# A change to a kernel

A Trainium2 kernel in raw Bass. Each change is traced through the code before it is run; then its result is given, and at the end why.

## The inputs

From the reference program:

~~~python
kernel_name = 'mk_flamingo_gated_d1_seqx_r4_1c35ac'
~~~

The reference program's inputs, by name, type and shape:

~~~text
x: float32 [32, 128, 512]
ctx_2048: float32 [32, 128, 512]
g_xattn: float32 [1]
g_ffn: float32 [1]
L0_xattn_Wq: float32 [512, 128]
L0_xattn_Wkv: float32 [1024, 128]
L0_xattn_Wout: float32 [128, 512]
L0_xattn_bout: float32 [128]
L0_ffn_w_gate: float32 [2048, 512]
L0_ffn_w_up: float32 [2048, 512]
L0_ffn_w_down: float32 [512, 2048]
~~~

## The kernel

This version passes the check below. Parts that the changes do not touch are left out, as marked.

~~~python
import concourse.bass as bass
from concourse import mybir
from contextlib import ExitStack
# ... lines 4 to 9 stand in the diff
def gated_cross_attention_and_bitlinear_ffn(
    nc, x, ctx, g_xattn, g_ffn, WqT, WkvT, WoutT, bout, w_gateT, w_upT, w_downT, hadamard, eye, y
):
    B, C, N = x.shape
    HID = WqT.shape[1]
    D = 64
    H = HID // D
    NP = H // 2
    NT = N // 128
    FF = w_gateT.shape[1]
    FC = FF // 128
    FS = FF // 512
    LN_EPS = 1e-5
    Q_EPS = 1e-5
# ... lines 24 to 26 left out
    with cm:
        def sb(name, shape, dt):
            return cm.enter_context(nc.sbuf_tensor(name, shape, dt))
        def pb(name, shape, dt):
            return cm.enter_context(nc.psum_tensor(name, shape, dt))
        def sem(name):
            return cm.enter_context(nc.semaphore(name))
        eye32 = sb("eye32", [128, 128], F32)
        eye16 = sb("eye16", [128, 128], F16)
        had16 = sb("had16", [128, 128], F16)
        ones32 = sb("ones32", [128, 128], F32)
        wqkv_hi = sb("wqkv_hi", [C, 3 * HID], F16)
# ... lines 39 to 56 stand in the diff
        a_mv = sb("a_mv", [128, 2], F32)
        a_rs = sb("a_rs", [128, 2], F32)
        xn = sb("xn", [128, N], F32)
# ... lines 60 to 73 stand in the diff
        xb = sb("xb", [128, N], F32)
        y1 = sb("y1", [128, N], F32)
        c_stat = sb("c_stat", [128, 6], F32)
        c_mv = sb("c_mv", [128, 2], F32)
# ... lines 78 to 83 left out
        th = sb("th", [128, 2, 512], F32)
        hb = sb("hb", [128, 2, FF], F32)
        hT = sb("hT", [128, 2, FF], F16)
        hq = hb[:, 0, 0:FF // 2].bitcast(F16)
        hqT = hT[:, 0, :].bitcast(BF16).rearrange("p (a t) -> p a t", a=FC)
        yo = z[:, 1, :]
        psA = pb("psA", [128, 2, 512], F32)
        psS = pb("psS", [128, 2, 512], F32)
# ... lines 92 to 117 stand in the diff
        o_free = sem("o_free")
        xb_done = sem("xb_done")
        c_chain = sem("c_chain")
# ... lines 121 to 126 left out
        xq_scale = sem("xq_scale")
        th_done = sem("th_done")
        fly_v, fly_p = sem("fly_v"), sem("fly_p")
        f2_max = sem("f2_max")
# ... lines 131 to 137 stand in the diff
        for h in range(H):
            O_ORDER.append(("pv", h))
            if h % 2 == 0 and h:
                O_ORDER.append(("oT", h // 2 - 1))
        O_ORDER += [("oT", NP - 1), ("out", 0)]
        O_USES = len(O_ORDER)
# ... lines 144 to 150 left out
        C_USES = len(C_ORDER)
# ... lines 152 to 155 left out
        FLY = 4
        def at(eng, s, per, n, k):
            v = n * per + k
            if isinstance(v, int):
                if v > 0:
                    eng.wait_ge(s, v)
                return
            eng.wait_ge(s, v)
        def before(u, uses):
            return (0, u - 2) if u >= 2 else (-1, max(v for v in range(uses) if v % 2 == u % 2))
        def o_use(name, i):
            return O_ORDER.index((name, i))
        def c_use(name, i):
            return C_ORDER.index((name, i))
        def c_free_count(u):
            if u == C_USES - 1:
                return y_done, 1, 1
# ... lines 173 to 231 stand in the diff
            o = hb[:, 1 - s % 2, :].rearrange("p (g two w) -> p g two w", two=2, w=w)
            return a, o
        def butterfly_waits(eng, n, s):
            if s == 0:
                at(eng, c_free_v, C_FREES_V, n, c_free_count(c_use("up", FS - 1))[2])
                at(eng, hq_done, 1, n, 0)
# ... lines 238 to 276 stand in the diff
                    heads = slice(4 * g + odd, 4 * g + odd + 3, 2)
                    own = slice(D * odd, D * odd + D)
                    for part, dst in ((2, k1[0:D, heads, :]), (3, k1[D:2 * D, heads, :]), (0, q1[0:D, heads, :]),
# ... lines 280 to 293 stand in the diff
            G = nc.gpsimd
            G.memset(minus_half[:], -0.5).then_inc(half_done, 1)
            G.memset(ln_eps[:], LN_EPS).then_inc(half_done, 1)
            pool.wait_ge(half_done, 2)
            def a_norm(n, par, _):
                at(pool, a_chain, A_CHAIN, n, 2)
                G.tensor_tensor(a_rs[:, 0:1], a_mv[:, 1:2], ln_eps[:], ALU.add).then_inc(a_var, 1)
# ... lines 301 to 307 stand in the diff
                G.tensor_tensor(c_hl[:, 1, :], ct[:], c_hl[:, 0, :], ALU.subtract).then_inc(a_lo, 1)
            def b_xb(n, par, _):
                at(pool, o_free, O_USES, n, 0)
                at(pool, x_in, 16, n, 16)
                G.tensor_tensor(xb[:], xt[:, par, :], bo[:, 1:2].to_broadcast([128, N]), ALU.add).then_inc(xb_done, 1)
            def c_norm(n, par, _):
                at(pool, c_chain, C_CHAIN, n, 2)
                G.tensor_tensor(c_rs[:, 0:1], c_mv[:, 1:2], ln_eps[:], ALU.add).then_inc(c_var, 1)
                at(pool, c_var, 1, n, 1)
                G.tensor_tensor(c_rs[:, 1:2], c_rs[:, 0:1], minus_half[:], ALU.pow).then_inc(c_rstd, 1)
                at(pool, c_chain, C_CHAIN, n, 3)
                at(pool, out_done, 16, n, 0)
                for stage in range(2):
# ... lines 321 to 325 left out
                    G.tensor_tensor(o[:, :, 0, :], a[:, :, 0, :], a[:, :, 1, :], ALU.add).then_inc(z_chain, 1)
                    G.tensor_tensor(o[:, :, 1, :], a[:, :, 0, :], a[:, :, 1, :], ALU.subtract).then_inc(z_chain, 1)
            def c_fly(n, par, s):
# ... lines 329 to 336 stand in the diff
            V.memset(ones32[:], 1.0).then_inc(ones_done, 1)
# ... lines 338 to 355 stand in the diff
            link(V.tensor_copy(wo_hi, wo_in))
# ... lines 357 to 383 stand in the diff
                at(dve, a_chain, A_CHAIN, n, 1)
                V.memset(idle[:], 0.0)
                V.bn_aggr(a_mv[:], a_stat[:]).then_inc(a_chain, 1)
                at(dve, a_rstd, 1, n, 1)
# ... lines 388 to 415 stand in the diff
                    return
                u = o_use("pv", h)
                at(dve, o_filled, O_USES, n, u + 1)
                o = psO[:, u % 2, 0:NT * (D + 1)].rearrange("p (t d) -> p t d", t=NT)
                at(dve, o_free, O_USES, n, u)
                V.reciprocal(rsum[:].unsqueeze(2), o[:, :, D:D + 1]).then_inc(o_rsum, 1)
# ... lines 422 to 424 left out
                V.tensor_tensor(O[:, :, h * D:(h + 1) * D], o[:, :, 0:D],
                                rsum[:].unsqueeze(2).to_broadcast([128, NT, D]), ALU.mult).then_inc(o_free, 1)
            def b_oT(n, par, p):
                at(dve, o_hi, NP, n, p + 1)
                V.tensor_tensor(OT[:, 1, p, :], psO[:, o_use("oT", p) % 2, :], OT[:, 0, p, :],
                                ALU.subtract).then_inc(o_free, 1)
            def b_out(n, par, _):
# ... lines 432 to 487 left out
                V.tensor_tensor(hT[:, 1, fl], psC[:, c_use("hT", q) % 2, :], hT[:, 0, fl],
                                ALU.subtract).then_inc(c_free_v, 1)
            def c_had2(n, par, q):
                at(dve, c_free_a, C_FREES_A, n, c_free_count(c_use("had2", q))[2])
                V.tensor_reduce(cs[:, 8 + q:9 + q], hb[:, 1, 512 * q:512 * q + 512], AX.X, ALU.max,
                                apply_absolute_value=True).then_inc(f2_max, 1)
            def c_hq(n, par, _):
                at(dve, f2_max, FS, n, FS)
                V.tensor_reduce(cs[:, 0:1], cs[:, 8:8 + FS], AX.X, ALU.max).then_inc(c_chain, 1)
                at(dve, c_chain, C_CHAIN, n, 9)
                V.tensor_scalar(cs[:, 1:2], cs[:, 0:1], 128.0 ** -0.5, Q_EPS, ALU.mult, ALU.max).then_inc(c_chain, 1)
                at(dve, c_chain, C_CHAIN, n, 10)
                V.reciprocal(cs[:, 2:3], cs[:, 1:2]).then_inc(c_chain, 1)
                V.tensor_scalar(cs[:, 7:8], cs[:, 1:2], ws[:, 7:8], None, ALU.mult).then_inc(c_chain, 1)
                at(dve, c_chain, C_CHAIN, n, 12)
                V.tensor_scalar(cs[:, 3:4], cs[:, 2:3], 127.0, 128.0 ** -0.5, ALU.mult, ALU.mult).then_inc(c_chain, 1)
                at(dve, c_chain, C_CHAIN, n, 13)
                at(dve, c_filled, C_USES, n, 0)
                V.tensor_scalar(hq, hb[:, 1, :], cs[:, 3:4], MAGIC, ALU.mult, ALU.add).then_inc(hq_done, 1)
            def c_hqT(n, par, q):
                u = c_use("hqT", q)
                at(dve, c_filled, C_USES, n, u + 1)
                V.tensor_scalar(hqT[:, 4 * q:4 * q + 4, :].rearrange("p a t -> p (a t)"),
                                psC[:, u % 2, 0:256].bitcast(F16), MAGIC, None, ALU.subtract).then_inc(c_free_v, 1)
            def c_down(n, par, _):
                at(dve, c_filled, C_USES, n, C_USES)
# ... lines 514 to 520 stand in the diff
        def _(act):
            S = nc.scalar
# ... lines 523 to 549 stand in the diff
                at(act, o_filled, O_USES, n, 0)
                S.copy(OT[:, 0, p, :], psO[:, u % 2, :]).then_inc(o_hi, 1)
            def c_zT(n, par, _):
                at(act, c_filled, C_USES, n, c_use("zT", 0) + 1)
                S.copy(zT[:, 0, :], psC[:, c_use("zT", 0) % 2, :]).then_inc(c_hi, 1)
            def c_had(n, par, _):
# ... lines 556 to 558 left out
            def c_gu(n, par, s):
# ... lines 560 to 562 left out
                S.activation(th[:, 0, :], psC[:, g % 2, :], ACT.Tanh, scale=cs[:, 4:5]).then_inc(th_done, 1)
            def c_hT(n, par, q):
                u = c_use("hT", q)
                at(act, c_filled, C_USES, n, u + 1)
                S.copy(hT[:, 0, 512 * q:512 * q + 512], psC[:, u % 2, :]).then_inc(c_hi, 1)
            def c_had2(n, par, q):
# ... lines 569 to 575 stand in the diff
            mm = nc.tensor.matmul
            def split(out, a_hi, a_lo, b_hi, b_lo, first=True, last=True):
                mm(out, a_hi, b_hi, start=first, stop=False)
# ... lines 579 to 629 stand in the diff
            def b_s(n, par, hj):
                h, jt = hj
                use = h * NT + jt
                if jt == 0 and h % 4 == 0:
                    at(pe, heads_in[h // 4], 16 * 12, n, 16 * 12)
                    at(pe, max_in[h // 4], 16, n, 16)
                off, u = before(use, S_USES)
                at(pe, p_done, S_USES, n, off * S_USES + u + 1)
                keys = slice(128 * jt, 128 * jt + 128)
                mm(psS[:, use % 2, :], k1[:, h, keys], q1[:, h, :], start=True, stop=False)
                mm(psS[:, use % 2, :], k2[:, h, keys], q2[:, h, :], start=False, stop=True).then_inc(s_filled, 1)
            def b_pv(n, par, hi):
                h, it = hi
                use = o_use("pv", h)
# ... lines 644 to 655 stand in the diff
                use = o_use("oT", p)
                off, u = before(use, O_USES)
                at(pe, o_free, O_USES, n, max(u, o_use("pv", 2 * p + 1)) + 1)
                for it in range(NT):
                    last = nc.tensor.transpose(psO[:, use % 2, 128 * it:128 * it + 128],
                                               O[:, it, 128 * p:128 * p + 128], eye32[:])
                last.then_inc(o_filled, 1)
            def b_out(n, par, _):
                use = o_use("out", 0)
                at(pe, o_free, O_USES, n, use)
                for p in range(NP):
                    last = split(psO[:, use % 2, :], wout_hi[:, p, :], wout_lo[:, p, :], OT[:, 0, p, :],
                                 OT[:, 1, p, :], p == 0, p == NP - 1)
                last.then_inc(o_filled, 1)
            def c_bank(n, name, i):
                use = c_use(name, i)
                off, u = before(use, C_USES)
# ... lines 673 to 675 left out
            def c_zT(n, par, _):
                out = c_bank(n, "zT", 0)
                at(pe, z_chain, 4, n, 4)
                for b in range(NT):
                    last = nc.tensor.transpose(out[:, 128 * b:128 * b + 128], z[:, 0, 128 * b:128 * b + 128], eye32[:])
                last.then_inc(c_filled, 1)
# ... lines 682 to 684 left out
            def c_had(n, par, _):
                out = c_bank(n, "had", 0)
                at(pe, c_free_v, C_FREES_V, n, 1)
                for b in range(NT):
                    last = hadamard128(out[:, 128 * b:128 * b + 128], zT, 128 * b)
                last.then_inc(c_filled, 1)
            def c_xqT(n, par, _):
                out = c_bank(n, "xqT", 0)
                at(pe, c_free_a, C_FREES_A, n, 1)
                for b in range(NT):
                    last = nc.tensor.transpose(out[:, 64 * b:64 * b + 64].bitcast(F16), xq[:, 128 * b:128 * b + 128],
                                               eye16[:])
                last.then_inc(c_filled, 1)
            def c_gu(n, par, s):
                if s == 0:
                    at(pe, c_free_v, C_FREES_V, n, c_free_count(c_use("xqT", 0))[2])
                for name, w in (("gate", wg_t), ("up", wu_t)):
                    out = c_bank(n, name, s)
                    for b in range(NT):
                        last = mm(out, xqT[:, b, :], w[:, b, 512 * s:512 * s + 512], start=b == 0, stop=b == NT - 1)
                    last.then_inc(c_filled, 1)
            def c_hT(n, par, q):
                out = c_bank(n, "hT", q)
                if q == 0:
                    at(pe, fly_v, FLY, n, FLY)
                    at(pe, fly_p, FLY, n, FLY)
                for b in range(4):
                    last = nc.tensor.transpose(out[:, 128 * b:128 * b + 128],
                                               hb[:, 0, 512 * q + 128 * b:512 * q + 128 * b + 128], eye32[:])
                last.then_inc(c_filled, 1)
            def c_had2(n, par, q):
                out = c_bank(n, "had2", q)
                at(pe, c_free_v, C_FREES_V, n, c_free_count(c_use("hT", q))[2])
                for b in range(4):
                    last = hadamard128(out[:, 128 * b:128 * b + 128], hT, 512 * q + 128 * b)
                last.then_inc(c_filled, 1)
            def c_hqT(n, par, q):
                out = c_bank(n, "hqT", q)
                at(pe, hq_done, 1, n, 1)
                for b in range(4):
                    last = nc.tensor.transpose(out[:, 64 * b:64 * b + 64].bitcast(F16),
                                               hq[:, 512 * q + 128 * b:512 * q + 128 * b + 128], eye16[:])
                last.then_inc(c_filled, 1)
            def c_down(n, par, _):
                out = c_bank(n, "down", 0)
                at(pe, c_free_v, C_FREES_V, n, c_free_count(c_use("hqT", FS - 1))[2])
# ... lines 731 to 737 stand in the diff
           L0_ffn_w_gate, L0_ffn_w_up, L0_ffn_w_down):
    import numpy as np
    import concourse.bacc as bacc
# ... lines 741 to 758 left out
~~~

## The check

Each version is built for the chip and then run in the instruction-level simulator with its race detector on. The run must end, and the outputs must be finite and agree with the reference within bounds. A version can fail by a data race, a semaphore race, a deadlock, NaN or inf, wrong values, a read of memory that it has not written, or a refusal by the build. The simulator fills memory that was never written with NaN and refuses most reads of bytes that still belong to an earlier tile.

## Change 1, to the kernel above

~~~diff
--- before.py
+++ after.py
@@ -4,6 +4,7 @@
 F32 = mybir.dt.float32
 F16 = mybir.dt.float16
 BF16 = mybir.dt.bfloat16
+F8 = mybir.dt.float8e4
 ALU = mybir.AluOpType
 ACT = mybir.ActivationFunctionType
 AX = mybir.AxisListType
@@ -39,18 +40,20 @@
         wqkv_lo = sb("wqkv_lo", [C, 3 * HID], F16)
         wout_hi = sb("wout_hi", [128, NP, C], F16)
         wout_lo = sb("wout_lo", [128, NP, C], F16)
-        wg_t = sb("wg_t", [128, NT, FF], BF16)
-        wu_t = sb("wu_t", [128, NT, FF], BF16)
-        wd_t = sb("wd_t", [128, FC, N], BF16)
+        wg_t = sb("wg_t", [128, NT, FF], F8)
+        wu_t = sb("wu_t", [128, NT, FF], F8)
+        wd_t = sb("wd_t", [128, FC, N], F8)
         gates = sb("gates", [128, 2], F32)
         tg = sb("tg", [128, 2], F32)
         bo = sb("bo", [128, 2], F32)
         ws = sb("ws", [128, 16], F32)
+        w_abs_sum = sb("w_abs_sum", [128, 4], F32)
         minus_half = sb("minus_half", [128, 1], F32)
         ln_eps = sb("ln_eps", [128, 1], F32)
         idle = sb("idle", [128, 1], F32)
         shift = sb("shift", [128, 1], F32)
         magic = sb("magic", [128, 1], F32)
+        w_seen = sb("w_seen", [128, 1], F32)
         xt = sb("xt", [128, 2, N], F32)
         ct = sb("ct", [128, N], F32)
         a_stat = sb("a_stat", [128, 6], F32)
@@ -60,14 +63,16 @@
         x_hl = sb("x_hl", [128, 2, N], F16)
         c_hl = sb("c_hl", [128, 2, N], F16)
         qk = sb("qk", [128, 4, NP, N], F16)
-        vt = sb("vt", [128, 2, NT, H, D + 1], F32)
+        v_hi = sb("v_hi", [128, 2, NT, H, D + 1], F16)
+        v_lo = sb("v_lo", [128, 2, NT, H, D], F16)
         neg_max = sb("neg_max", [128, H, NT], F16)
         max_row = sb("max_row", [4 * NT, 2, 128], F16)
         k1 = sb("k1", [128, H, N], F16)
         q1 = sb("q1", [128, H, N], F16)
         k2 = sb("k2", [D + 1, H, N], F16)
         q2 = sb("q2", [D + 1, H, N], F16)
-        P = sb("P", [128, 2, NT, N], F32)
+        P = sb("P", [128, 2, 2 * N], F32)
+        P_hl = sb("P_hl", [128, 2, 2, NT, N], F16)
         rsum = sb("rsum", [128, NT], F32)
         O = sb("O", [128, NT, HID], F32)
         OT = sb("OT", [128, 2, NP, N], F16)
@@ -92,26 +97,24 @@
         psO = pb("psO", [128, 2, 512], F32)
         psC = pb("psC", [128, 2, 512], F32)
         consts_in, attn_w_in = sem("consts_in"), sem("attn_w_in")
-        ffn_w_in = [sem("ffn_w_in_0"), sem("ffn_w_in_1")]
         had_copied = sem("had_copied")
         attn_w_split = sem("attn_w_split")
-        ternary_done = sem("ternary_done")
+        raw_in = [sem("raw_in_0"), sem("raw_in_1"), sem("raw_in_2")]
+        raw_free, abs_done, ternary_done = sem("raw_free"), sem("abs_done"), sem("ternary_done")
         w_chain = sem("w_chain")
         w_rowsum, w_sum = sem("w_rowsum"), sem("w_sum")
-        ones_done, tanh_done, w_ready, half_done = sem("ones_done"), sem("tanh_done"), sem("w_ready"), sem("half_done")
+        ones_done, tb_done, tanh_done, w_ready, half_done = sem("ones_done"), sem("tb_done"), sem("tanh_done"), sem("w_ready"), sem("half_done")
         x_in, ctx_in, out_done = sem("x_in"), sem("ctx_in"), sem("out_done")
         a_chain = sem("a_chain")
         a_var, a_rstd = sem("a_var"), sem("a_rstd")
         a_hi, a_lo = sem("a_hi"), sem("a_lo")
         a_filled = sem("a_filled")
         a_split_hi = sem("a_split_hi")
-        a_split = sem("a_split")
-        a_vcopy = sem("a_vcopy")
-        a_max_done = sem("a_max_done")
-        max_row_done = sem("max_row_done")
+        a_free = sem("a_free")
         heads_in, max_in = [sem("heads_in_0"), sem("heads_in_1")], [sem("max_in_0"), sem("max_in_1")]
         s_filled = sem("s_filled")
         p_done = sem("p_done")
+        p_hi, p_lo = sem("p_hi"), sem("p_lo")
         o_filled = sem("o_filled")
         o_rsum = sem("o_rsum")
         o_hi = sem("o_hi")
@@ -131,7 +134,15 @@
         hq_scale, hq_done = sem("hq_scale"), sem("hq_done")
         y_done = sem("y_done")
         sync_passed = sem("sync_passed")
-        A_USES = 3 * NT + H * NT + 2
+        A_ORDER = [("q", 0), ("k", 0)]
+        for p in range(NP):
+            between = {1: [("v", p)], 3: [("q", p + 1)], 5: [("k", p + 1)]} if p < NP - 1 else {1: [("v", p)]}
+            for i in range(2 * NT):
+                A_ORDER += [("max", 2 * NT * p + i)] + between.get(i, [])
+            if p == NP // 2:
+                A_ORDER.insert(len(A_ORDER) - 7, ("row", 0))
+        A_ORDER += [("row", 1)]
+        A_USES = len(A_ORDER)
         S_USES = H * NT
         HALF = H * NT // 2
         O_ORDER = []
@@ -173,59 +184,70 @@
             mine = C_ORDER[u][0] in SCALAR_FREES
             count = sum((name in SCALAR_FREES) == mine for name, _ in C_ORDER[:u + 1])
             return (c_free_a, C_FREES_A, count) if mine else (c_free_v, C_FREES_V, count)
-        def max_use(i):
-            return 3 * NT + i + (1 if i >= HALF + SM_LEAD else 0)
+        def a_use(name, i):
+            return A_ORDER.index((name, i))
+        LAST_PROJECTION = max(u for u, (name, _) in enumerate(A_ORDER) if name in "qkv")
         def max_head(i):
             return 2 * (i // (2 * NT)) + i % 2
         def max_tile(i):
             return i // 2 % NT
-        SM_LEAD = 2
-        ROW_USE = [3 * NT + HALF + SM_LEAD, A_USES - 1]
+        LOADS = [(m, piece) for m in range(3) for piece in (0, 1, 2, 3, 0)]
+        W_STEPS = [("w_load", 0), ("w_load", 1), ("w_load", 2)]
+        for m in range(3):
+            i = 5 * m
+            W_STEPS += [("w_abs", i), ("w_load", i + 3), ("w_abs", i + 1), ("w_abs", i + 2), ("w_abs", i + 3),
+                        ("w_scale", m)]
+            for j in range(1, 5):
+                W_STEPS += [("w_round", i + j)] + ([("w_load", i + j + 3)] if i + j + 3 < len(LOADS) else [])
+        W_STEPS.append(("w_ready", 0))
         TICKS = H * NT
+        PV_LAG = 6
         PLAN = [[] for _ in range(TICKS)]
         for k in range(TICKS):
             PLAN[k].append((0, "b_s", (k // NT, k % NT)))
-            if k >= NT:
-                h = k // NT - 1
-                PLAN[k].append((0, "b_pv", (h, k % NT)))
-                if k % NT == NT - 1 and h % 2 == 0 and h:
-                    PLAN[k].append((0, "b_oT", h // 2 - 1))
-            else:
-                PLAN[k].append((-1, "b_pv", (H - 1, k)))
-        PLAN[3].append((-1, "b_oT", NP - 1))
-        PLAN[6].append((0, "b_xb", 0))
-        PLAN[0].append((1, "a_load", 0))
+            j = (k - PV_LAG) % TICKS
+            offset = 0 if k >= PV_LAG else -1
+            PLAN[k].append((offset, "b_pv", (j // NT, j % NT)))
+            if j % NT == NT - 1 and j // NT % 2 == 0 and j // NT:
+                PLAN[k].append((offset, "b_oT", j // NT // 2 - 1))
+        PLAN[PV_LAG - 1].append((-1, "b_oT", NP - 1))
+        PLAN[PV_LAG].insert(1, (-1, "b_out", 0))
+        PLAN[4].append((0, "b_xb", 0))
+        PLAN[0].append((0, "a_heads", 1))
         PLAN[1].append((0, "a_maxrow", 1))
-        PLAN[2].append((1, "a_norm", 0))
-        PLAN[4][1:1] = [(1, "a_proj", 0), (1, "a_proj", 1), (-1, "b_out", 0)]
-        for i in range(2, 3 * NT):
-            PLAN[5 + (i - 2) * 7 // (3 * NT - 2)].append((1, "a_proj", i))
-        for i in range(H * NT):
-            PLAN[12 + i * 20 // (H * NT)].append((1, "a_max", i))
-            if i == HALF + SM_LEAD - 1:
-                PLAN[12 + i * 20 // (H * NT)].append((1, "a_maxrow", 0))
-        PLAN[23].append((1, "a_heads", 0))
-        PLAN[31].append((1, "a_heads", 1))
-        for k, name, i in ([(7, "c_norm", 0), (9, "c_zT", 0), (10, "c_had", 0), (12, "c_xqT", 0)]
-                           + [(13 + s, "c_gu", s) for s in range(FS)]
-                           + [(17 + s, "c_fly", s) for s in range(FLY)]
-                           + [(21, "c_hT", 0), (22, "c_hT", 1), (22, "c_had2", 0), (23, "c_hT", 2),
-                              (23, "c_had2", 1), (24, "c_hT", 3), (24, "c_had2", 2), (25, "c_had2", 3), (26, "c_hq", 0)]
-                           + [(28 + q // 2, "c_hqT", q) for q in range(FS)] + [(30, "c_down", 0)]):
-            PLAN[k].append((-1, name, i))
+        PLAN[8].append((2, "a_load", 0))
+        for i, (name, j) in enumerate(A_ORDER[:-1]):
+            step = {"max": "a_max", "row": "a_maxrow"}.get(name, "a_proj")
+            PLAN[2 + i * (TICKS - 2) // (A_USES - 1)].append((1, step, (name, j) if step == "a_proj" else j))
+        PLAN[17].append((1, "a_heads", 0))
+        PLAN[30].append((2, "a_norm", 0))
+        C_START = PV_LAG + 2
+        for k, name, i in ([(0, "c_norm", 0), (2, "c_zT", 0), (3, "c_had", 0), (5, "c_xqT", 0)]
+                           + [(6 + s, "c_gu", s) for s in range(FS)]
+                           + [(10 + s, "c_fly", s) for s in range(FLY)]
+                           + [(15, "c_hT", 0), (16, "c_hT", 1), (17, "c_had2", 0), (18, "c_hT", 2),
+                              (19, "c_had2", 1), (20, "c_hT", 3), (21, "c_had2", 2), (22, "c_had2", 3), (23, "c_hq", 0)]
+                           + [(25 + q, "c_hqT", q) for q in range(FS)] + [(29, "c_down", 0)]):
+            k += C_START
+            PLAN[k % TICKS].insert(len(PLAN[k % TICKS]), (-1 - k // TICKS, name, i))
         def run(eng, steps_of):
-            def iteration(t, parity, elements=None):
-                for tick in PLAN:
+            def iteration(t, parity, check):
+                for k, tick in enumerate(PLAN):
                     for offset, name, i in tick:
-                        if name in steps_of and (elements is None or 0 <= t + offset < B):
+                        if name in steps_of and (not check or 0 <= t + offset < B):
                             steps_of[name](t + offset, (parity + offset) % 2, i)
-            for t in (-1, 0, 1):
-                iteration(t, t % 2, B)
-            with eng.Fori(2, B - 2, 2) as t:
-                iteration(t, 0)
-                iteration(t + 1, 1)
-            for t in range(B - 2, B + 1):
-                iteration(t, t % 2, B)
+                    if check and t in (-1, 0):
+                        part = (t + 1) * TICKS + k
+                        for name, i in W_STEPS[part * len(W_STEPS) // (2 * TICKS):(part + 1) * len(W_STEPS) // (2 * TICKS)]:
+                            if name in steps_of:
+                                steps_of[name](i)
+            for t in range(-2, 4):
+                iteration(t, t % 2, True)
+            with eng.Fori(4, B - 3, 2) as t:
+                iteration(t, 0, False)
+                iteration(t + 1, 1, False)
+            for t in range(B - 2, B + 2):
+                iteration(t, t % 2, True)
         def butterfly(s):
             w = 128 << s
             a = hb[:, s % 2, :].rearrange("p (g two w) -> p g two w", two=2, w=w)
@@ -238,39 +260,50 @@
             else:
                 at(eng, fly_v, FLY, n, s)
                 at(eng, fly_p, FLY, n, s)
+        def projected(u):
+            return sum(name in "qkv" for name, _ in A_ORDER[:u + 1])
+        def halves_of(tile, par):
+            name, i = tile
+            if name == "v":
+                return v_hi[:, par, i, :, 0:D], v_lo[:, par, i, :, :]
+            part = 0 if name == "q" else 2
+            return qk[:, part, i, :], qk[:, part + 1, i, :]
+        def shaped_as(dst, bank):
+            return bank if len(dst.shape) == 2 else bank.rearrange("p (h d) -> p h d", h=H)
         block = cm.enter_context(nc.Block())
-        raw = [P[:, :, :, :].rearrange("p a b c -> p (a b c)"), hb[:, :, :].rearrange("p a b -> p (a b)")]
-        RAW = 2 * FF
+        attn_raw = P[:, :, :].rearrange("p a b -> p (a b)")
+        raw = [hb[:, 0, :], hb[:, 1, :], hT[:, :, :].rearrange("p a f -> p (a f)").bitcast(F32)]
+        raw_abs = P_hl[:, 0, 0, :, :].rearrange("p t i -> p (t i)")
+        w_below = th[:, :, :].rearrange("p a f -> p (a f)").bitcast(BF16)
         TERNARY = [(w_gateT, wg_t), (w_upT, wu_t), (w_downT, wd_t)]
+        def piece_of(w, m, piece):
+            kk = FF // TERNARY[m][1].shape[2]
+            return w[:, piece * kk:(piece + 1) * kk, :]
         @block.sync
         def _(sp):
-            for dst, src in ((eye32[:], eye), (hb[:, 0, 0:128], hadamard),
+            for dst, src in ((eye32[:], eye), (th[:, 0, 0:128], hadamard),
                              (gates[:, 0:1], g_xattn.unsqueeze(0).to_broadcast([128, 1])),
                              (gates[:, 1:2], g_ffn.unsqueeze(0).to_broadcast([128, 1])),
                              (bo[:, 0:1], bout.unsqueeze(1))):
                 sp.dma_start(dst, src).then_inc(consts_in, 16)
-            sp.dma_start(raw[0][:, 0:HID], WqT).then_inc(attn_w_in, 16)
-            sp.dma_start(raw[0][:, HID:3 * HID], WkvT).then_inc(attn_w_in, 16)
-            sp.dma_start(raw[0][:, 3 * HID:3 * HID + NP * C].rearrange("p (a c) -> p a c", a=NP),
+            sp.dma_start(attn_raw[:, 0:HID], WqT).then_inc(attn_w_in, 16)
+            sp.dma_start(attn_raw[:, HID:3 * HID], WkvT).then_inc(attn_w_in, 16)
+            sp.dma_start(attn_raw[:, 3 * HID:3 * HID + NP * C].rearrange("p (a c) -> p a c", a=NP),
                          WoutT.rearrange("(a p) c -> p a c", p=128)).then_inc(attn_w_in, 16)
-            for m, (w, t) in enumerate(TERNARY):
-                if m == 0:
-                    sp.wait_ge(attn_w_split, 1)
-                    sp.wait_ge(had_copied, 1)
-                else:
-                    sp.wait_ge(ternary_done, m)
-                kk = RAW // t.shape[2]
-                wv = w.rearrange("(a p) f -> p a f", p=128)
-                for piece in range(2):
-                    sp.dma_start(raw[piece].rearrange("p (a f) -> p a f", a=kk),
-                                 wv[:, piece * kk:(piece + 1) * kk, :]).then_inc(ffn_w_in[piece], 16)
+            def w_load(i):
+                m, piece = LOADS[i]
+                w, t = TERNARY[m]
+                if i >= 3:
+                    sp.wait_ge(raw_free, i - 2)
+                sp.dma_start(raw[i % 3].rearrange("p (a f) -> p a f", f=t.shape[2]),
+                             piece_of(w.rearrange("(a p) f -> p a f", p=128), m, piece)).then_inc(raw_in[i % 3], 16)
             def a_load(n, par, _):
                 at(sp, xb_done, 1, n, -1)
                 sp.dma_start(xt[:, par, :], x[n]).then_inc(x_in, 16)
                 at(sp, a_lo, 2, n, 0)
                 sp.dma_start(ct[:], ctx[n]).then_inc(ctx_in, 16)
             def a_heads(n, par, g):
-                at(sp, a_split, 2 * NT, n, 2 * NT)
+                at(sp, a_free, A_USES, n, a_use("k", 2 * g + 1) + 1)
                 at(sp, s_filled, S_USES, n, (g + 1) * HALF - S_USES)
                 pairs = slice(g * NP // 2, (g + 1) * NP // 2)
                 for odd in range(2):
@@ -280,14 +313,14 @@
                                       (0, q1[D:2 * D, heads, :]), (2, k2[0:D, heads, :]), (1, q2[0:D, heads, :])):
                         sp.dma_start(dst, qk[own, part, pairs, :]).then_inc(heads_in[g], 16)
             def a_maxrow(n, par, g):
-                at(sp, max_row_done, 2, n, g + 1)
+                at(sp, a_free, A_USES, n, a_use("row", g) + 1)
                 sp.sem_inc(sync_passed, 1)
                 at(sp, s_filled, S_USES, n, (g + 1) * HALF - S_USES)
                 sp.dma_start(q2[D:D + 1, 4 * g:4 * g + 4, :], max_row[:, g, :]).then_inc(max_in[g], 16)
             def c_down(n, par, _):
                 at(sp, y_done, 1, n, 1)
                 sp.dma_start(y[n], yo).then_inc(out_done, 16)
-            run(sp, dict(a_load=a_load, a_heads=a_heads, a_maxrow=a_maxrow, c_down=c_down))
+            run(sp, dict(w_load=w_load, a_load=a_load, a_heads=a_heads, a_maxrow=a_maxrow, c_down=c_down))
             sp.wait_ge(out_done, 16 * B)
         @block.gpsimd
         def _(pool):
@@ -301,7 +334,7 @@
                 at(pool, a_var, 1, n, 1)
                 at(pool, a_hi, 3, n, 0)
                 G.tensor_tensor(a_rs[:, 1:2], a_rs[:, 0:1], minus_half[:], ALU.pow).then_inc(a_rstd, 1)
-                at(pool, a_filled, A_USES, n, 3 * NT - A_USES)
+                at(pool, a_filled, A_USES, n, LAST_PROJECTION + 1 - A_USES)
                 at(pool, a_hi, 3, n, 2)
                 G.tensor_tensor(x_hl[:, 1, :], xn[:], x_hl[:, 0, :], ALU.subtract).then_inc(a_lo, 1)
                 at(pool, a_hi, 3, n, 3)
@@ -329,8 +362,19 @@
                 butterfly_waits(pool, n, s)
                 a, o = butterfly(s)
                 G.tensor_tensor(o[:, :, 1, :], a[:, :, 0, :], a[:, :, 1, :], ALU.subtract).then_inc(fly_p, 1)
-            pool.wait_ge(w_ready, 1)
-            run(pool, dict(a_norm=a_norm, b_xb=b_xb, c_norm=c_norm, c_fly=c_fly))
+            def b_s(n, par, hj):
+                h, jt = hj
+                if jt % 2 == 0:
+                    return
+                c = (h * NT + jt) // 2
+                off, last = (0, h - 2) if h >= 2 else (-1, H + h - 2)
+                at(pool, o_filled, O_USES, n, off * O_USES + o_use("pv", last) + 1)
+                at(pool, p_hi, S_USES // 2, n, c + 1)
+                part = slice(jt - 1, jt + 1)
+                G.tensor_tensor(P_hl[:, h % 2, 1, part, :], P[:, c % 2, :].rearrange("p (t i) -> p t i", t=2),
+                                P_hl[:, h % 2, 0, part, :], ALU.subtract).then_inc(p_lo, 1)
+            pool.wait_ge(tb_done, 1)
+            run(pool, dict(b_s=b_s, a_norm=a_norm, b_xb=b_xb, c_norm=c_norm, c_fly=c_fly))
         @block.vector
         def _(dve):
             V = nc.vector
@@ -338,18 +382,18 @@
             V.memset(shift[:], EXP_SHIFT).then_inc(ones_done, 1)
             V.memset(magic[:], MAGIC).then_inc(ones_done, 1)
             V.memset(k2[D:D + 1, :, :], 1.0).then_inc(ones_done, 1)
-            V.memset(vt[:, :, :, :, D:D + 1].rearrange("p a t h o -> p (a t h) o"), 1.0).then_inc(ones_done, 1)
+            V.memset(v_hi[:, :, :, :, D:D + 1].rearrange("p a t h o -> p (a t h) o"), 1.0).then_inc(ones_done, 1)
             dve.wait_ge(consts_in, 16 * 5)
             V.tensor_copy(eye16[:], eye32[:]).then_inc(ones_done, 1)
-            V.tensor_copy(had16[:], hb[:, 0, 0:128]).then_inc(had_copied, 1)
+            V.tensor_copy(had16[:], th[:, 0, 0:128]).then_inc(had_copied, 1)
             links = [0]
             def link(ins):
                 links[0] += 1
                 ins.then_inc(w_chain, 1)
                 dve.wait_ge(w_chain, links[0])
             dve.wait_ge(attn_w_in, 16 * 3)
-            w_in = raw[0][:, 0:3 * HID]
-            wo_in = raw[0][:, 3 * HID:3 * HID + NP * C]
+            w_in = attn_raw[:, 0:3 * HID]
+            wo_in = attn_raw[:, 3 * HID:3 * HID + NP * C]
             wo_hi = wout_hi[:, :, :].rearrange("p a c -> p (a c)")
             wo_lo = wout_lo[:, :, :].rearrange("p a c -> p (a c)")
             link(V.tensor_copy(wqkv_hi[:], w_in))
@@ -357,27 +401,28 @@
             link(V.tensor_tensor(wqkv_lo[:], w_in, wqkv_hi[:], ALU.subtract))
             V.tensor_tensor(wo_lo, wo_in, wo_hi, ALU.subtract).then_inc(attn_w_split, 1)
             dve.wait_ge(tanh_done, 1)
-            link(V.tensor_tensor(bo[:, 1:2], bo[:, 0:1], tg[:, 0:1], ALU.mult))
-            below = k1[:, :, :].rearrange("p a f -> p (a f)").bitcast(BF16)
-            for m, (w, t) in enumerate(TERNARY):
-                kk = RAW // t.shape[2]
-                for piece in range(2):
-                    dve.wait_ge(ffn_w_in[piece], 16 * (m + 1))
-                    link(V.tensor_reduce(ws[:, 8 + piece:9 + piece], raw[piece], AX.X, ALU.add,
-                                         apply_absolute_value=True))
-                V.tensor_tensor(ws[:, 10:11], ws[:, 8:9], ws[:, 9:10], ALU.add).then_inc(w_rowsum, 1)
+            V.tensor_tensor(bo[:, 1:2], bo[:, 0:1], tg[:, 0:1], ALU.mult).then_inc(tb_done, 1)
+            dve.wait_ge(tb_done, 1)
+            dve.wait_ge(had_copied, 1)
+            def w_scale(m):
+                dve.wait_ge(abs_done, 4 * (m + 1))
+                V.tensor_reduce(ws[:, 12:13], w_abs_sum[:], AX.X, ALU.add).then_inc(w_rowsum, 1)
                 dve.wait_ge(w_sum, m + 1)
-                link(V.tensor_scalar(ws[:, m:m + 1], psO[:, 0, 0:1], 1.0 / (N * FF), Q_EPS, ALU.mult, ALU.max))
-                link(V.reciprocal(ws[:, 4 + m:5 + m], ws[:, m:m + 1]))
-                for piece in range(2):
-                    above = t[:, piece * kk:(piece + 1) * kk, :].rearrange("p a f -> p (a f)")
-                    link(V.tensor_scalar(above, raw[piece], ws[:, 4 + m:5 + m], 0.5, ALU.mult, ALU.is_gt))
-                    link(V.tensor_scalar(below, raw[piece], ws[:, 4 + m:5 + m], -0.5, ALU.mult, ALU.is_lt))
-                    link(V.tensor_tensor(above, above, below, ALU.subtract))
-                V.tensor_copy(ws[:, 11:12], ws[:, m:m + 1]).then_inc(ternary_done, 1)
-            link(V.tensor_scalar(ws[:, 4:7], ws[:, 0:3], 1.0 / 127.0, None, ALU.mult))
-            V.tensor_tensor(ws[:, 7:8], ws[:, 6:7], tg[:, 1:2], ALU.mult).then_inc(w_ready, 1)
-            dve.wait_ge(w_ready, 1)
+                link(V.tensor_scalar(ws[:, m:m + 1], psC[:, 0, 0:1], 1.0 / (N * FF), Q_EPS, ALU.mult, ALU.max))
+                link(V.tensor_scalar(ws[:, 4 + m:5 + m], ws[:, m:m + 1], 0.5, None, ALU.mult))
+                link(V.tensor_scalar(ws[:, 8 + m:9 + m], ws[:, m:m + 1], -0.5, None, ALU.mult))
+            def w_round(i):
+                m, piece = LOADS[i]
+                t = piece_of(TERNARY[m][1], m, piece).rearrange("p a f -> p (a f)")
+                dve.wait_ge(raw_in[i % 3], 16 * (i // 3 + 1))
+                link(V.tensor_scalar(w_below, raw[i % 3], ws[:, 8 + m:9 + m], None, ALU.is_lt))
+                V.scalar_tensor_tensor(t, raw[i % 3], ws[:, 4 + m:5 + m], w_below, ALU.is_gt,
+                                       ALU.subtract, saturate=False).then_inc(raw_free, 1)
+                dve.wait_ge(raw_free, i + 1)
+            def w_finish(_):
+                link(V.tensor_scalar(ws[:, 4:7], ws[:, 0:3], 1.0 / 127.0, None, ALU.mult))
+                V.tensor_tensor(ws[:, 7:8], ws[:, 6:7], tg[:, 1:2], ALU.mult).then_inc(w_ready, 1)
+                dve.wait_ge(w_ready, 1)
             def a_norm(n, par, _):
                 at(dve, x_in, 16, n, 16)
                 V.bn_stats(a_stat[:], xt[:, par, :]).then_inc(a_chain, 1)
@@ -388,28 +433,27 @@
                 V.tensor_scalar(xn[:], xt[:, par, :], a_mv[:, 0:1], a_rs[:, 1:2], ALU.subtract,
                                 ALU.mult).then_inc(a_hi, 1)
                 at(dve, a_hi, 3, n, 1)
-                at(dve, a_filled, A_USES, n, 3 * NT - A_USES)
+                at(dve, a_filled, A_USES, n, LAST_PROJECTION + 1 - A_USES)
                 V.tensor_copy(x_hl[:, 0, :], xn[:]).then_inc(a_hi, 1)
                 at(dve, ctx_in, 16, n, 16)
                 V.tensor_copy(c_hl[:, 0, :], ct[:]).then_inc(a_hi, 1)
-            def a_proj(n, par, i):
-                if i < 2 * NT:
-                    lo, p = (1, i) if i < NT else (3, i - NT)
-                    at(dve, a_split_hi, 2 * NT, n, i + 1)
-                    V.tensor_tensor(qk[:, lo, p, :], psA[:, i % 2, :], qk[:, lo - 1, p, :],
-                                    ALU.subtract).then_inc(a_split, 1)
+            def a_proj(n, par, tile):
+                u = A_ORDER.index(tile)
+                at(dve, a_split_hi, 3 * NT, n, projected(u))
+                hi, lo = halves_of(tile, par)
+                V.tensor_tensor(lo, shaped_as(lo, psA[:, u % 2, :]), hi, ALU.subtract).then_inc(a_free, 1)
             def a_max(n, par, i):
-                h, it, u = max_head(i), max_tile(i), max_use(i)
+                h, it, u = max_head(i), max_tile(i), a_use("max", i)
                 if i % HALF == 0:
-                    at(dve, a_filled, A_USES, n, ROW_USE[i // HALF] + 1 - A_USES)
+                    at(dve, a_filled, A_USES, n, a_use("row", i // HALF) + 1 - A_USES)
                 at(dve, a_filled, A_USES, n, u + 1)
                 V.tensor_reduce(neg_max[:, h, it:it + 1], psA[:, u % 2, :], AX.X, ALU.max,
-                                negate=True).then_inc(a_max_done, 1)
+                                negate=True).then_inc(a_free, 1)
             def a_maxrow(n, par, g):
-                u = ROW_USE[g]
+                u = a_use("row", g)
                 at(dve, a_filled, A_USES, n, u + 1)
                 at(dve, max_in[g], 16, n, 0)
-                V.tensor_copy(max_row[:, g, :], psA[0:4 * NT, u % 2, 0:64].bitcast(F16)).then_inc(max_row_done, 1)
+                V.tensor_copy(max_row[:, g, :], psA[0:4 * NT, u % 2, 0:64].bitcast(F16)).then_inc(a_free, 1)
             def b_pv(n, par, hi):
                 h, it = hi
                 if it != NT - 1:
@@ -514,7 +558,7 @@
                 at(dve, out_done, 16, n, 0)
                 V.scalar_tensor_tensor(yo, psC[:, (C_USES - 1) % 2, :], cs[:, 7:8], y1[:], ALU.mult,
                                        ALU.add).then_inc(y_done, 1)
-            run(dve, dict(a_norm=a_norm, a_proj=a_proj, a_max=a_max, a_maxrow=a_maxrow, b_pv=b_pv, b_oT=b_oT,
+            run(dve, dict(w_scale=w_scale, w_round=w_round, w_ready=w_finish, a_norm=a_norm, a_proj=a_proj, a_max=a_max, a_maxrow=a_maxrow, b_pv=b_pv, b_oT=b_oT,
                           b_out=b_out, c_norm=c_norm, c_zT=c_zT, c_had=c_had, c_xqT=c_xqT, c_gu=c_gu, c_fly=c_fly,
                           c_hT=c_hT, c_had2=c_had2, c_hq=c_hq, c_hqT=c_hqT, c_down=c_down))
         @block.scalar
@@ -523,27 +567,43 @@
             act.wait_ge(consts_in, 16 * 5)
             S.activation(tg[:], gates[:], ACT.Tanh).then_inc(tanh_done, 1)
             act.wait_ge(ones_done, 6)
-            def a_proj(n, par, i):
-                at(act, a_filled, A_USES, n, i + 1)
-                if i < 2 * NT:
-                    hi, p = (0, i) if i < NT else (2, i - NT)
-                    if i == 0:
-                        at(act, heads_in[0], 16 * 12, n, 0)
-                        at(act, heads_in[1], 16 * 12, n, 0)
-                        at(act, a_filled, A_USES, n, 0)
-                    S.copy(qk[:, hi, p, :], psA[:, i % 2, :]).then_inc(a_split_hi, 1)
-                else:
+            def w_abs(i):
+                m, piece = LOADS[i]
+                act.wait_ge(raw_in[i % 3], 16 * (i // 3 + 1))
+                if piece == 0:
+                    act.wait_ge(had_copied, 1)
+                    if m:
+                        act.wait_ge(w_rowsum, m)
+                S.activation(raw_abs[:], raw[i % 3], ACT.Abs, accum_out=w_abs_sum[:, piece:piece + 1]).then_inc(abs_done, 1)
+                act.wait_ge(abs_done, 4 * m + piece + 1)
+                if piece == 0:
+                    S.copy(w_seen[:], w_abs_sum[:, 0:1]).then_inc(raw_free, 1)
+            def a_proj(n, par, tile):
+                u = A_ORDER.index(tile)
+                at(act, a_filled, A_USES, n, u + 1)
+                name, i = tile
+                if name == "q":
+                    if i % 2 == 0:
+                        at(act, heads_in[i // 2], 16 * 12, n, 0)
+                elif name == "v" and i == 0:
                     at(act, o_filled, O_USES, n, o_use("pv", H - 1) + 1 - 2 * O_USES)
-                    S.copy(vt[:, par, i - 2 * NT, :, 0:D],
-                           psA[:, i % 2, :].rearrange("p (h d) -> p h d", h=H)).then_inc(a_vcopy, 1)
+                hi, _ = halves_of(tile, par)
+                S.copy(hi, shaped_as(hi, psA[:, u % 2, :])).then_inc(a_split_hi, 1)
             def b_s(n, par, hj):
                 h, jt = hj
                 u = h * NT + jt
+                c = u // 2
                 at(act, s_filled, S_USES, n, u + 1)
-                if jt == 0:
+                if jt % 2 == 0:
+                    at(act, p_lo, S_USES // 2, n, c - 1)
+                S.activation(P[:, c % 2, (jt % 2) * N:(jt % 2 + 1) * N], psS[:, u % 2, :], ACT.Exp,
+                             bias=shift[:]).then_inc(p_done, 1)
+                if jt % 2:
                     off, last = (0, h - 2) if h >= 2 else (-1, H + h - 2)
                     at(act, o_filled, O_USES, n, off * O_USES + o_use("pv", last) + 1)
-                S.activation(P[:, h % 2, jt, :], psS[:, u % 2, :], ACT.Exp, bias=shift[:]).then_inc(p_done, 1)
+                    at(act, p_done, S_USES, n, u + 1)
+                    S.copy(P_hl[:, h % 2, 0, jt - 1:jt + 1, :],
+                           P[:, c % 2, :].rearrange("p (t i) -> p t i", t=2)).then_inc(p_hi, 1)
             def b_oT(n, par, p):
                 u = o_use("oT", p)
                 at(act, o_filled, O_USES, n, u + 1)
@@ -569,7 +629,8 @@
                 u = c_use("had2", q)
                 at(act, c_filled, C_USES, n, u + 1)
                 S.copy(hb[:, 1, 512 * q:512 * q + 512], psC[:, u % 2, :]).then_inc(c_free_a, 1)
-            run(act, dict(a_proj=a_proj, b_s=b_s, b_oT=b_oT, c_zT=c_zT, c_had=c_had, c_gu=c_gu, c_hT=c_hT,
+            act.wait_ge(attn_w_split, 1)
+            run(act, dict(w_abs=w_abs, a_proj=a_proj, b_s=b_s, b_oT=b_oT, c_zT=c_zT, c_had=c_had, c_gu=c_gu, c_hT=c_hT,
                           c_had2=c_had2))
         @block.tensor
         def _(pe):
@@ -579,51 +640,44 @@
                 mm(out, a_lo, b_hi, start=False, stop=False)
                 return mm(out, a_hi, b_lo, start=False, stop=last)
             pe.wait_ge(ones_done, 6)
-            for m in range(len(TERNARY)):
+            pe.wait_ge(attn_w_split, 1)
+            def w_scale(m):
                 pe.wait_ge(w_rowsum, m + 1)
-                mm(psO[:, 0, 0:1], ones32[:], ws[:, 10:11], start=True, stop=True).then_inc(w_sum, 1)
-            pe.wait_ge(w_ready, 1)
-            def a_proj(n, par, i):
-                off, u = before(i, A_USES)
-                if i < 2:
-                    if u == ROW_USE[1]:
-                        at(pe, max_row_done, 2, n, 0)
-                    else:
-                        at(pe, a_max_done, H * NT, n, 0)
-                elif u < 2 * NT:
-                    at(pe, a_split, 2 * NT, n, u + 1)
-                else:
-                    at(pe, a_vcopy, NT, n, u - 2 * NT + 1)
-                out = psA[:, i % 2, :]
-                if i == 0:
+                mm(psC[:, 0, 0:1], ones32[:], ws[:, 12:13], start=True, stop=True).then_inc(w_sum, 1)
+            def w_finish(_):
+                pe.wait_ge(w_ready, 1)
+            def a_bank(n, use):
+                off, u = before(use, A_USES)
+                at(pe, a_free, A_USES, n, off * A_USES + u + 1)
+                return psA[:, use % 2, :]
+            def a_proj(n, par, tile):
+                use = A_ORDER.index(tile)
+                out = a_bank(n, use)
+                if use == 0:
                     at(pe, a_hi, 3, n, 3)
                     at(pe, a_lo, 2, n, 2)
-                if i < 2 * NT:
-                    cols = slice(128 * i, 128 * i + 128)
-                    s = x_hl if i < NT else c_hl
-                    split(out, wqkv_hi[:, cols], wqkv_lo[:, cols], s[:, 0, :], s[:, 1, :]).then_inc(a_filled, 1)
+                name, i = tile
+                cols = slice(128 * i, 128 * i + 128)
+                if name == "v":
+                    v = slice(2 * HID, 3 * HID)
+                    last = split(out, c_hl[:, 0, cols], c_hl[:, 1, cols], wqkv_hi[:, v], wqkv_lo[:, v])
                 else:
-                    keys = slice(128 * (i - 2 * NT), 128 * (i - 2 * NT) + 128)
-                    v = slice(2 * HID, 3 * HID)
-                    split(out, c_hl[:, 0, keys], c_hl[:, 1, keys], wqkv_hi[:, v], wqkv_lo[:, v]).then_inc(a_filled, 1)
+                    w = slice(cols.start + HID * (name == "k"), cols.stop + HID * (name == "k"))
+                    of = x_hl if name == "q" else c_hl
+                    last = split(out, wqkv_hi[:, w], wqkv_lo[:, w], of[:, 0, :], of[:, 1, :])
+                last.then_inc(a_filled, 1)
             def a_max(n, par, i):
-                h, it, use = max_head(i), max_tile(i), max_use(i)
-                off, u = before(use, A_USES)
-                if u < 3 * NT:
-                    at(pe, a_vcopy, NT, n, u - 2 * NT + 1)
-                elif u == ROW_USE[0]:
-                    at(pe, max_row_done, 2, n, 1)
-                else:
-                    at(pe, a_max_done, H * NT, n, [max_use(j) for j in range(H * NT)].index(u) + 1)
-                if i == 0:
-                    at(pe, a_split, 2 * NT, n, 2 * NT)
+                h, it, use = max_head(i), max_tile(i), a_use("max", i)
+                out = a_bank(n, use)
+                if i % (2 * NT) == 0:
+                    at(pe, a_split_hi, 3 * NT, n, projected(a_use("k", h // 2)))
                 rows = slice(D * (h % 2), D * (h % 2) + D)
-                mm(psA[:, use % 2, :], qk[rows, 0, h // 2, 128 * it:128 * it + 128], qk[rows, 2, h // 2, :],
+                mm(out, qk[rows, 0, h // 2, 128 * it:128 * it + 128], qk[rows, 2, h // 2, :],
                    start=True, stop=True).then_inc(a_filled, 1)
             def a_maxrow(n, par, g):
-                use = ROW_USE[g]
-                done = [j for j in range(H * NT) if max_use(j) < use and (max_use(j) % 2 == use % 2 or j < (g + 1) * HALF)]
-                at(pe, a_max_done, H * NT, n, max(done) + 1)
+                use = a_use("row", g)
+                a_bank(n, use)
+                at(pe, a_free, A_USES, n, a_use("max", (g + 1) * HALF - 1) + 1)
                 nc.tensor.transpose(psA[0:4 * NT, use % 2, 0:64].bitcast(F16),
                                     neg_max[:, 4 * g:4 * g + 4, :].rearrange("p h t -> p (h t)"),
                                     eye16[:]).then_inc(a_filled, 1)
@@ -644,12 +698,14 @@
                 if it == 0:
                     off, u = before(use, O_USES)
                     at(pe, o_free, O_USES, n, off * O_USES + u + 1)
-                    at(pe, p_done, S_USES, n, (h + 1) * NT)
-                    at(pe, a_vcopy, NT, n, NT)
+                    at(pe, p_lo, S_USES // 2, n, (h + 1) * NT // 2)
+                    at(pe, a_free, A_USES, n, a_use("v", NT - 1) + 1)
                 out = psO[:, use % 2, it * (D + 1):(it + 1) * (D + 1)]
                 for jt in range(NT):
-                    last = mm(out, P[:, h % 2, jt, 128 * it:128 * it + 128], vt[:, par, jt, h, :],
-                              start=jt == 0, stop=jt == NT - 1)
+                    hi, lo = (P_hl[:, h % 2, half, jt, 128 * it:128 * it + 128] for half in range(2))
+                    mm(out, hi, v_hi[:, par, jt, h, :], start=jt == 0, stop=False)
+                    mm(out[:, 0:D], hi, v_lo[:, par, jt, h, :], start=False, stop=False)
+                    last = mm(out, lo, v_hi[:, par, jt, h, :], start=False, stop=jt == NT - 1)
                 if it == NT - 1:
                     last.then_inc(o_filled, 1)
             def b_oT(n, par, p):
@@ -731,7 +787,7 @@
                 for c in range(FC):
                     last = mm(out, hqT[:, c, :], wd_t[:, c, :], start=c == 0, stop=c == FC - 1)
                 last.then_inc(c_filled, 1)
-            run(pe, dict(a_proj=a_proj, a_max=a_max, a_maxrow=a_maxrow, b_s=b_s, b_pv=b_pv, b_oT=b_oT, b_out=b_out,
+            run(pe, dict(w_scale=w_scale, w_ready=w_finish, a_proj=a_proj, a_max=a_max, a_maxrow=a_maxrow, b_s=b_s, b_pv=b_pv, b_oT=b_oT, b_out=b_out,
                          c_zT=c_zT, c_had=c_had, c_xqT=c_xqT, c_gu=c_gu, c_hT=c_hT, c_had2=c_had2, c_hqT=c_hqT,
                          c_down=c_down))
 def kernel(x, ctx_2048, g_xattn, g_ffn, L0_xattn_Wq, L0_xattn_Wkv, L0_xattn_Wout, L0_xattn_bout,
~~~

### Trace

1. Hunks in order.
- The FFN weights become F8. `w_abs_sum`, `w_seen`, `v_hi`/`v_lo`, `P` [128,2,2N] and `P_hl` [128,2,2,NT,N] F16 appear.
- Semaphores `raw_in`, `raw_free`, `abs_done`, `tb_done`, `a_free`, `p_hi` and `p_lo` replace the old ones.
- `A_ORDER` replaces the arithmetic on psA uses.
- `W_STEPS` and a new `PLAN` with `PV_LAG = 6` change the schedule. `run` covers t from -2 and interleaves the weight steps.
- Helpers and staging aliases are added: `attn_raw` on P, `raw` on hb and hT, `raw_abs` on P_hl, `w_below` on th.
- The sync queue gets `w_load` and new waits in `a_heads` and `a_maxrow`.
- Pool gets `b_s`. DVE gets `w_scale`, `w_round`, `w_finish` and a generic `a_proj`. ACT gets `w_abs` and a split `b_s`. PE gets `w_scale`, `a_bank` and three matmuls per PV tile.

2. Sizes. The aliases fit with N=512, HID=512, H=8, NT=4, NP=4, FF=2048. `attn_raw` has 2·2·512 = 2048 fp32 columns, and 3·512 + 4·128 = 2048. `raw[2]` is 2·2048 F16, which is 2048 fp32. `raw_abs` is 4·512 = 2048 F16 columns. `w_below` is 1024 fp32 seen as 2048 BF16. The weights fall by 24 KiB per partition in all, P grows from 16 to 8 + 16 KiB, and v stays nearly equal, so space shrinks.

3. psA uses. `A_ORDER` has 12 projections, 32 maxima and 2 rows, 46 in all. Each use gets one `a_free` increment, from DVE (`a_proj`, `a_max`, `a_maxrow`). `a_bank` waits for use-2. Use 0 waits for the last even use of n-1, index 44, count 45, and use 1 for 46. All the increments come from one in-order engine. Do PE reads of old qk survive the overwrite? ACT waits for `a_filled` at u+1, and the skill's PSUM page has matmuls completing in program order, so the earlier maxima are done. `heads_in[i // 2]` covers the DMA reads. This closes.

4. The v buffers and a possible deadlock. v0 is index 4, at tick 2 + 4·30//45 = 4 of t = n-1. ACT waits there for pv(7) of n-2, which PE issues at tick 5. Before it PE needs `b_s` use 5, which needs `p_done` of use 3 (ACT tick 3), and A index 4, which needs use 2 freed (DVE tick 3). `c_hqT` 3 at tick 4 needs the bank of `c_hqT` 1, freed by DVE at tick 2. Nothing in that path needs ACT after tick 4, so there is no cycle there.

5. Softmax chunks. For chunk c, ACT writes `P[:, c % 2, ...]` after `p_lo` reaches c-1, which means chunk c-2 is done. At odd jt ACT waits for `p_done` u+1, then writes `P_hl[:, h % 2, 0, ...]` and increments `p_hi`. Pool waits for c+1, writes the low half and increments `p_lo`. Both wait on `o_filled` for pv(h-2). PE waits for `p_lo` (h+1)·2 before pv(h). ACT at tick 4h+1 waits for pv(h-2,3), which PE issues at tick 4h+1 after `b_s`. That is satisfiable. Among these steps alone P_hl is ordered.

6. Who else writes P_hl? `raw_abs = P_hl[:, 0, 0, :, :]` is the output of `S.activation(raw_abs[:], raw[i % 3], ACT.Abs, ...)` in `w_abs`. Is every `w_abs` over before the first attention data is there? `run` places the weight steps at t in (-1, 0), and `b_s` has offset 0, so attention for n=0 runs at t=0.

7. Count of W_STEPS. There are 3 first loads. m=0 and m=1 each give 6 steps, 4 rounds and 4 loads, 14 each. m=2 gives 6 + 4 + 1 = 11 (i+j+3 is 14, then 15 and above is dropped). One ready makes 3+14+14+11+1 = 43. The m=2 block starts at index 31: `w_abs` 10 at 31, load 13 at 32, `w_abs` 11, 12, 13 at 33, 34, 35. Index x runs in the first part with (part+1)·43//64 > x. For 31, 48·43//64 = 32, so part 47, which is t=0, tick 15. Index 33 is part 50 (tick 18), 34 is part 52 (tick 20), 35 is part 53 (tick 21).

8. What lives in P_hl[:,0,0] then? For h=2, ACT writes it at ticks 9 and 11. PE reads it in pv(2, it), ticks 4·2+it+6 = 14, 15, 16, 17. At tick 15 ACT issues `w_abs(10)` right after its `b_s`. Its waits are `raw_in[1]` at 16·4, `had_copied`, and `w_rowsum` at 2. None concerns PV.
Do ACT's earlier waits order it? The `b_s` at tick 15 is h=3, jt=3; its `o_filled` wait is for pv(1). `s_filled` at 16 says that PE finished score use 15, which comes before pv(2,1) in PE's tick 15. `o_filled` for pv(2) is only incremented at it=3, tick 17. So PE's reads `P_hl[:, 0, 0, jt, 128*it:...]` for it=1..3 have no order with ACT's write of the same 2048 columns. The skill's overview says that engines run in parallel and are ordered only by semaphores.

9. The later ones. For h=4, ACT writes jt 0,1 at tick 17 and jt 2,3 at tick 19. `w_abs` at 18, 20 and 21 overwrites them before pv(4) at ticks 22 to 25, and may also meet Pool's read of the high half. Those values would also be wrong: |w| in place of exp.

10. Remaining places. PE's `w_scale` uses psC[:,0,0:1] at t ≤ 0, while the C steps of n=0 start at t=1, so that bank is free. hb, hT and th are likewise first used by C at t=1. `w_load` waits for `raw_free` i-2: its increments alternate between ACT (piece 0) and DVE. ACT's increment 5m+1 needs `w_rowsum` m, yet the fourth round of the previous m, on DVE, is not waited for by it. ACT's `w_abs(5)` could increment while DVE still rounds load 4. Does something block that? `raw_in[2]` for load 5 needs `raw_free` 3 only, so ACT can pass with count 4 made by a different increment. That is a possible semaphore race of `w_load` 7 and the DVE wait `raw_free` i+1. ACT's own tick waits may order part of it, but no direct wait does.

11. Weighing. The sure fault is the unordered write of `raw_abs` against the PE reads of pv(2) in t=0, with corrupted heads behind it. The `raw_free` counting fault is possible and would be of the semaphore kind, met earlier if the scheduling waits do not close it. The detector is expected to report the memory conflict on P_hl as a data race before any output is compared.

Verdict before the run: it fails with a data race (chance of passing: 5 in 100).

### Result

The version failed with a semaphore race.

~~~text
SemaphoreRace: SP (I-93) waits for semaphore $107 raw_free >= 5, which can be met by DVE (I-1462) (incremented it to 5) and also by Activation (I-4088) (incremented it to 6): on hardware the wait may pass after either.
~~~

## Trying a fix

Step 10 found it: `w_load(7)` waits for `raw_free` 5, meant for DVE's `w_round(4)`, while ACT's `w_abs(5)`, reported as 6, may count first. `w_abs(10)` slips alike. Making piece 0 wait covers both; `raw_abs` also leaves `P_hl` for `th`, curing steps 8 and 9.

~~~diff
--- before.py
+++ after.py
@@ -274,5 +274,5 @@
         attn_raw = P[:, :, :].rearrange("p a b -> p (a b)")
         raw = [hb[:, 0, :], hb[:, 1, :], hT[:, :, :].rearrange("p a f -> p (a f)").bitcast(F32)]
-        raw_abs = P_hl[:, 0, 0, :, :].rearrange("p t i -> p (t i)")
+        raw_abs = th[:, :, :].rearrange("p a f -> p (a f)").bitcast(BF16)
         w_below = th[:, :, :].rearrange("p a f -> p (a f)").bitcast(BF16)
         TERNARY = [(w_gateT, wg_t), (w_upT, wu_t), (w_downT, wd_t)]
@@ -575,4 +575,5 @@
                     if m:
                         act.wait_ge(w_rowsum, m)
+                        act.wait_ge(raw_free, 5 * m)
                 S.activation(raw_abs[:], raw[i % 3], ACT.Abs, accum_out=w_abs_sum[:, piece:piece + 1]).then_inc(abs_done, 1)
                 act.wait_ge(abs_done, 4 * m + piece + 1)
~~~

ACT's sixth and eleventh increments now follow DVE's fifth and tenth. The awaited rounds stand earlier in `W_STEPS`, so no cycle should arise. Sharing `th` is ordered: `had_copied` covers its first use, `raw_free` the previous matrix's rounds, and `abs_done` the next rounds. It holds 2048 BF16 columns, and no space is added. Left-out lines, FP8 rounding or another hidden semaphore fault remain the risk. Chance of passing: 80 in 100.

The patched version passed the check.

The pass confirms the two edits together, and the patched version was not run on a chip. The wait cures the counting fault; moving `raw_abs` was not tested alone. ACT's piece 0 sum no longer overlaps the previous matrix's last round, an order that the shared `th` needs anyway. "ACT's sixth and eleventh increments" and "DVE's fifth and tenth" are false as counts per engine: those are the values of the shared count. Of the first ten increments, DVE makes eight and ACT two.

## Why change 1 failed

A wait for a count needs every later increment ordered after the wait or after the increments it counted; the message applies this rule, and ACT's had neither order. A chip would be harmed too, since the DMA could overwrite `raw[1]` while DVE reads it, and the Trainium skill's architecture page says engines are ordered only by semaphores. The earlier kernel was protected because DVE alone raised `ternary_done`.

The trace in hindsight. Step 10 reached the right place, then said that ACT's "own tick waits may order part of it", and step 11 ranked the fault as only possible. No tick wait was tested. The last one before `w_abs(5)` is in `a_proj` for k 3 at tick 24, use 33 of psA, whose bank needs only the maximum that DVE reduces at tick 22. Round 4 is index 15, in part 23, after that maximum, so no wait of ACT follows round 4. Step 10 also said that ACT "can pass with count 4", but in that version ACT never waits on `raw_free`; it only raises it.

Order of meeting was not counted either. `w_load` 7 is index 16 of `W_STEPS` and `w_abs(5)` index 17, in parts 25 and 26, so both lie in t = -1. The P_hl conflict begins at t = 0, tick 15.

Recounted, steps 7 and 8 hold: `w_abs(10)` writes `P_hl[:, 0, 0]` among the pv(2) reads of ticks 14 to 17. It is a likely second fault, which no run showed. The patched version lacks it, because `raw_abs` moved to `th`.

To carry over. When a change lets two engines increment one counting semaphore, list for each increment the waits in front of it. For each wait for a count, check that every increment which it does not count is ordered after the wait or after the increments that it counts.
